# A change to a kernel

A Trainium2 kernel in raw Bass for eight cores. Each change is traced through the code before it is run; then its result is given, and at the end why.

## The inputs

From the reference program:

~~~python
kernel_name = 'mk_seq_postln_d1_jaxref_r8_e93d8a'
~~~

The reference program's inputs, by name, type and shape, before any split over the cores:

~~~text
L0_attn_x: float32 [2, 2048, 128]
L0_attn_W_in: float32 [128, 512]
L0_attn_conv_w: float32 [256, 1, 4]
L0_attn_conv_b: float32 [256]
L0_attn_W_x: float32 [256, 33]
L0_attn_A_log: float32 [256, 16]
L0_attn_D_param: float32 [256]
L0_attn_dt_bias: float32 [256]
L0_attn_W_out: float32 [256, 128]
L0_ffn_w_gate: float32 [352, 128]
L0_ffn_w_up: float32 [352, 128]
L0_ffn_w_down: float32 [128, 352]
~~~

## The kernel

This version passes the check below. Parts that the changes do not touch are left out, as marked.

~~~python
from contextlib import ExitStack
import concourse.bass as bass
from concourse import mybir
F32 = mybir.dt.float32
BF16 = mybir.dt.bfloat16
ALU = mybir.AluOpType
ACT = mybir.ActivationFunctionType
AX_X = mybir.AxisListType.X
P = 128
DM = 128
NH = 2
DI = NH * P
NS = 16
NTAP = 4
HALO = NTAP - 1
FI = 352
FJ = -(-FI // P)
FP = FJ * P
QB = 16
# ... lines 20 to 26 left out
T = 512
N_PRE_T = 3 * T
LEN = (T, 2 * T, T)
N_PRE = len(LEN) - 1
SEG = N_PRE
OFF = tuple(sum(LEN[:c]) for c in range(N_PRE + 1))
PIECES = tuple(n // T for n in LEN)
ALL_T = sum(LEN)
TT = T // P
GROUPS = tuple((t, t + 1) for t in range(TT))
Q_FIRST = tuple(lo * FI // QB for lo, _ in GROUPS)
VEC_STATES = ((0, 2, 5, 7, 9, 12, 14), (1, 3, 7, 10, 14))
# ... lines 39 to 58 left out
AT_TURN = 14
FFN_ORDER = (0, 1, 2, 0, 0, 3, 0, 1, 0, 1, 0, 1, 0, 2, 0, 2, 1, 2, 0, 1, 0, 1, 1, 2, 3, 2, 3, 2, 3, 2, 1, 3,
             1, 3, 3, 3, 2, 0, 2, 3, 0, 3, 0, 0, 0, 1, 1, 0, 1, 0, 2, 1, 2, 1, 3, 2, 3, 1, 2, 1, 2, 3, 3, 3,
             2, 2, 3, 3, 0, 1, 0, 1, 2, 2, 3, 3, 2, 3)
N_WEIGHT = 8
N_WIDE = N_WEIGHT // 2
N_BROW = 2
N_CROW = 3
# ... lines 67 to 73 stand in the diff
ROWS = N_SPLIT * 2 * NS
LOOK = 2
LAG = 2
WARM_UP = 12
WARM_FIR = 14
WARM_X = (16, 0, 0, 0)
WARM_H = (4, 2, 2, 0)
QSTEPS = 8
Q_ABS = 5
PACK = {}
for _name, _width in (("conv_b", NH), ("taps", NH * NTAP), ("dt_bias", NH), ("D", NH), ("valid", N_PRE_T // T), ("A_log", NH * NS),
                      ("W_x", NH * (2 * NS + 1)), ("eye", P), ("pick", 2 * NS)):
    PACK[_name] = (sum(w for _, w in PACK.values()), _width)
PACK_COLS = sum(w for _, w in PACK.values())
def is_vec(c, s):
    return s in VEC_STATES[c]
def drives(c, s, half=NH - 1):
    done = sum(t < s + (half == NH - 1) for t in VEC_STATES[c]) * PIECES[c]
    return sum(len(VEC_STATES[b]) * PIECES[b] for b in range(c)) + done + (half < NH - 1)
def weighed(c, s, half=NH - 1):
    done = sum(t not in VEC_STATES[c] for t in range(s + (half == NH - 1))) * PIECES[c]
    return sum((NS - len(VEC_STATES[b])) * PIECES[b] for b in range(c)) + done + (half < NH - 1)
# ... lines 96 to 102 stand in the diff
    return max(((b, t) for b in range(N_PRE) for t in VEC_STATES[b] if (b, t) < (c, s)), default=None)
def mamba_ffn_program(nc, x_pre, x_seg, x_rows, pack, taps, w_in_d, w_out_d, w_ffn, out):
    ctx = ExitStack()
    with ctx:
        def sb(name, shape, dt=F32):
            return ctx.enter_context(nc.sbuf_tensor(name, shape, dt))
        def bank(name):
            return ctx.enter_context(nc.psum_tensor(name, [P, T], F32))
        def sem(name):
            return ctx.enter_context(nc.semaphore(name))
        packed = sb("packed", [P, PACK_COLS])
        def param(name, *shape):
            at, width = PACK[name]
            t = packed[:, at:at + width]
            return t.rearrange("p (h n) -> p h n", h=NH) if shape else t
        conv_bias, dt_b, d_skip, valid, ident, pick = (param(n) for n in ("conv_b", "dt_bias", "D", "valid", "eye", "pick"))
# ... lines 119 to 130 left out
        minus_half = sb("minus_half", [P, TT])
        eps = sb("eps", [P, TT])
# ... lines 133 to 136 left out
        pick_row = sb("pick_row", [ROWS, 2 * NS], BF16)
        neg_eye = sb("neg_eye", [(N_SPLIT - 1) * 2 * NS, 2 * NS], BF16)
        bc_rest = sb("bc_rest", [4 * NS, T])
        bc_parts = sb("bc_parts", [ROWS, ALL_T], BF16)
        dt = sb("dt", [P, NH, ALL_T])
        u = sb("u", [P, NH, ALL_T])
        lag = sb("lag", [P, NH, 1 + N_PRE_T])
        weight = sb("weight", [P, N_WEIGHT, NH * T])
# ... lines 145 to 150 stand in the diff
        stats = sb("stats", [P, 2, TT, 6])
        mean_var = sb("mean_var", [P, 2, TT, 2])
        rstd = sb("rstd", [P, 2, TT])
        shift = sb("shift", [P, 2, TT])
        x1 = sb("x1", [P, TT, DM])
        x1_q = sb("x1_q", [P, TT, DM])
        x1_qt = sb("x1_qt", [P, T])
        gate = sb("gate", [P, TT, FI])
        hid = sb("hid", [P, TT, FI])
        w_raw = gate[:, :, :].rearrange("p t f -> p (t f)")[:, 0:WCOLS]
        w_quant = hid[:, :, :].rearrange("p t f -> p (t f)")[:, 0:3 * FP]
        hid_q = sb("hid_q", [P, TT, FP])
        hid_qt = sb("hid_qt", [P, FJ, T])
        out_rows = sb("out_rows", [P, TT, DM])
        q_scale = sb("q_scale", [P, TT * FI // QB])
        q_inv = sb("q_inv", [P, TT * FI // QB])
        q_n = sb("q_n", [P, TT * FI])
        q_m = sb("q_m", [P, WCOLS])
        x_scale = sb("x_scale", [P, TT, DM // QB])
        x_mid = sb("x_mid", [P, TT, DM])
        def tokens(c, piece=None):
            if piece is None:
                return slice(OFF[c], OFF[c] + LEN[c])
            return slice(OFF[c] + piece * T, OFF[c] + (piece + 1) * T)
# ... lines 175 to 178 left out
        def c_row_at(s):
            return xc[:, 0, s % N_CROW * T:(s % N_CROW + 1) * T]
        def weight_at(c, s, half):
            if PIECES[c] == 2:
                return weight[:, s % N_WIDE * 2 + half]
            return weight[:, s % N_WEIGHT, half * T:(half + 1) * T]
        kd_banks = ctx.enter_context(nc.psum_tensor("kd_banks", [P, 4, T], F32))
        row_banks = ctx.enter_context(nc.psum_tensor("row_banks", [P, 4, T], F32))
        def wide(banks, first):
            return banks[:, first:first + 2].rearrange("p b t -> p (b t)")
        d_banks = kd_banks[:, 2:4]
        d_bank = [kd_banks[:, 2 + half] for half in range(NH)]
        b_bank = [row_banks[:, i] for i in range(4)]
        k_bank = [kd_banks[:, i] for i in range(2)]
        conv_bank = [k_bank, [wide(kd_banks, 0), wide(kd_banks, 2)], k_bank]
        fir_bank = [wide(kd_banks, 2), wide(kd_banks, 0)]
        r_bank = [k_bank[0], wide(kd_banks, 0), k_bank[0]]
        bc_bank = [k_bank[1], wide(kd_banks, 2), k_bank[1]]
        zero_bank = [b_bank[3], wide(kd_banks, 0)]
        drive_banks = [row_banks[:, 2:4], kd_banks[:, 2:4]]
        drive_wide = wide(kd_banks, 2)
        def piece_of(bank, piece):
# ... lines 201 to 209 stand in the diff
            return banks[:, first * n * P:(first + 1) * n * P]
        out_at = [tile_at(banks[0], g) for g, banks in enumerate(first_banks)]
        x_m_at = [tile_at(banks[0], g, 2) for g, banks in enumerate(first_banks)]
        turn_x_at = [tile_at(banks[0], g, 3) for g, banks in enumerate(first_banks)]
        gate_at = [[bank[:, 0:FI] for bank in banks] for banks in first_banks]
        up_at = [[bank[:, 0:FI] for bank in banks] for banks in second_banks]
        down_at = [tile_at(banks[0], g) for g, banks in enumerate(second_banks)]
        turn_h_at = [banks[0][:, 0:FP] for banks in first_banks]
        h_m_at = [banks[0][:, 0:FI] for banks in second_banks]
# ... lines 219 to 251 left out
        bc_ready = sem("bc_ready")
        v_ready = sem("v_ready")
        sp_exp = sem("sp_exp")
        sp_ln = sem("sp_ln")
        dt_ready = sem("dt_ready")
        lag_ready = sem("lag_ready")
        u_ready = sem("u_ready")
        b_rep = sem("b_rep")
        drive_done = sem("drive_done")
        w_ready = sem("w_ready")
# ... lines 262 to 267 stand in the diff
        b_row_ready = sem("b_row_ready")
        pdrive_ready = sem("pdrive_ready")
        c_ready = sem("c_ready")
        h_ready = sem("h_ready")
        prod_ready = sem("prod_ready")
        v_prod_ready = sem("v_prod_ready")
        summed = sem("summed")
        y_ready = sem("y_ready")
        out_done = sem("out_done")
        bn = [[sem(f"bn{i}_{p}") for p in range(len(GROUPS))] for i in range(2)]
        mv = [[sem(f"mv{i}_{p}") for p in range(len(GROUPS))] for i in range(2)]
        var = [[sem(f"var{i}_{p}") for p in range(len(GROUPS))] for i in range(2)]
        shift_ready = [[sem(f"shift_ready{i}_{p}") for p in range(len(GROUPS))] for i in range(2)]
        rstd_ready = [[sem(f"rstd_ready{i}_{p}") for p in range(len(GROUPS))] for i in range(2)]
        normed = [[sem(f"normed{i}_{p}") for p in range(len(GROUPS))] for i in range(2)]
# ... lines 283 to 298 stand in the diff
        @block.sync
        def _(sp):
            first = T + HALO
            sp.dma_start(pre_t[:, 0:first], x_pre[:, 0:first]).then_inc(first_loaded, 16)
            for half in reversed(range(NH)):
                at = slice(half * P, (half + 1) * P)
                sp.dma_start(taps_bc[:, at, :], taps[:, at, :].broadcast_to([P, P, NTAP])).then_inc(taps_loaded[half], 16)
                if half == 1:
                    sp.dma_start(pre_t[:, first:], x_pre[:, first:]).then_inc(pre_loaded, 16)
# ... lines 308 to 312 left out
            for (lo, hi), last_norm in zip(GROUPS, normed[1]):
# ... lines 314 to 316 left out
            sp.wait_ge(stored, 16 * len(GROUPS))
        @block.tensor
        def _(pe):
            mm, turn = nc.tensor.matmul, nc.tensor.transpose
            def conv(c, half, piece, taps):
                if piece == 0 and taps[0] == 0:
                    if c == 1 and half == 0:
                        pe.wait_ge(dt_ready, NH)
                        pe.wait_ge(bc_ready, 1)
# ... lines 326 to 330 left out
                    if c == SEG:
                        pe.wait_ge(x_loaded, 32)
                        pe.wait_ge(lag_ready, N_PRE * NH)
                for tap in taps:
                    if c == SEG:
                        moving = seg_t[:, tap:tap + T]
                    else:
                        first = OFF[c] + piece * T + HALO - tap
                        moving = pre_t[:, first:first + T]
                    last = mm(piece_of(conv_bank[c][half], piece), w_conv[:, tap, half * P:(half + 1) * P], moving,
                              start=tap == 0, stop=tap == NTAP - 1)
                if taps[-1] + 1 == NTAP and piece + 1 == PIECES[c]:
                    last.then_inc(conv_done[half], 1)
            def project(half):
                bank = fir_bank[half]
                mm(bank[:, 0:T], w_in[:, half * P:(half + 1) * P], pre_t[:, 0:T], start=True, stop=True)
                mm(bank[:, T:T + HALO], w_in[:, half * P:(half + 1) * P], pre_t[:, T:T + HALO],
                   start=True, stop=True).then_inc(projected, 1)
            def z(half):
                pe.wait_ge(acc_done, sums(*last_vec(1, AT_Z + 1)))
                mm(d_bank[half], w_in[:, DI + half * P:DI + (half + 1) * P], seg_t[:, HALO:HALO + T],
                   start=True, stop=True).then_inc(z_done, 1)
            def r(c, piece):
# ... lines 354 to 356 left out
                for half in range(NH):
                    last = mm(piece_of(r_bank[c], piece), w_x[:, half, 2 * NS:2 * NS + 1].broadcast_to([P, P]),
                              xc[:, half, tokens(c, piece)], start=half == 0, stop=half == NH - 1)
                last.then_inc(r_done, 1)
            def bc(c, piece):
# ... lines 362 to 364 left out
                for half in range(NH):
                    by = w_x[:, half, 0:2 * NS] if c == SEG else w_valid[:, OFF[c] // T + piece, half]
                    last = mm(piece_of(bc_bank[c], piece)[0:2 * NS], by, xc[:, half, tokens(c, piece)],
                              start=half == 0, stop=half == NH - 1)
                last.then_inc(bc_done, 1)
            def less(c, part):
# ... lines 371 to 374 left out
                for piece in range(PIECES[c]):
                    last = mm(piece_of(bc_bank[c], piece)[0:2 * NS], neg_eye[taken, :], bc_parts[taken, tokens(c, piece)],
                              start=False, stop=True, skip_group_check=True)
                last.then_inc(rest_done, 1)
            def row_read(c, s):
                if is_vec(c, s):
                    pe.wait_ge(drive_done, drives(c, s))
                else:
                    pe.wait_ge(acc_done, sums(c, s))
            def stay_warm(bank, products):
                last = None
                for _ in range(products):
                    last = mm(bank, zeros[:, 0:P], zeros[:, 0:bank.shape[-1]], start=True, stop=True)
                return last
            def zero_r():
                pe.wait_ge(dt_ready, 2 * NH)
                for piece in range(PIECES[1]):
                    last = stay_warm(piece_of(zero_bank[1], piece), 1)
                last.then_inc(d_zeroed, 1)
            def row(c, s):
                if s == 0:
                    pe.wait_ge(bc_ready, c + 1)
                if (c, s) == (0, 0):
                    pe.wait_ge(pick_ready, 1)
                if s >= N_BROW:
                    row_read(c, s - N_BROW)
                if (c, s) == (1, 0):
                    pe.wait_ge(acc_done, sums(*last_vec(1, 0)))
                if (c, s) == (1, 1):
                    row_read(0, NS - 2)
                    row_read(0, NS - 1)
                for piece in range(PIECES[c]):
# ... lines 407 to 418 stand in the diff
                    last = turn(k_bank[n % 2][:, j * P:(j + 1) * P],
                                w_quant[:, (n * FJ + j) * P:(n * FJ + j + 1) * P], ident)
                last.then_inc(w_turned, 1)
            pe.wait_ge(zeros_ready, 1)
            stay_warm(zero_bank[0], WARM_UP).then_inc(d_zeroed, 1)
            pe.wait_ge(first_loaded, 16)
            pe.wait_ge(w_loaded, 16)
            for half in range(NH):
                project(half)
            stay_warm(b_bank[0], WARM_FIR)
# ... lines 429 to 431 left out
            for s in range(N_BROW):
                row(0, s)
            conv(1, 1, 1, range(NTAP))
            for s in range(NS):
                if s + N_BROW < NS:
                    row(0, s + N_BROW)
# ... lines 438 to 450 left out
            for s in range(NS):
                if s + N_BROW < NS:
                    row(1, s + N_BROW)
                if s == AT_SEG_TAPS: conv(SEG, 0, 0, range(0, 2))
                if s == AT_SEG_TAPS + 1: conv(SEG, 0, 0, range(2, 4))
                if s == AT_SEG_TAPS + 2: conv(SEG, 1, 0, range(0, 2))
                if s == AT_SEG_TAPS + 3: conv(SEG, 1, 0, range(2, 4))
                if s == AT_Z:
                    z(0)
                    z(1)
                if s == AT_R[1]: r(SEG, 0)
# ... lines 462 to 482 stand in the diff
                for half in range(NH):
                    mm(y_bank[half][:, :], skip_diag[:, half], xc[:, half, tokens(SEG)], start=True, stop=False)
            def add(s, half):
                if (s, half) in V_PROD:
                    pe.wait_ge(v_prod_ready, V_PROD.index((s, half)) + 1)
                else:
                    pe.wait_ge(prod_ready, NH * s + half + 1)
                mm(y_bank[half][:, :], ident, prod_at(s, half), start=False,
                   stop=s == NS - 1).then_inc(summed, 1)
            def out_proj(g):
                pe.wait_ge(y_ready, g + 1)
                pe.wait_ge(h_ready, NH * NS)
                pe.wait_ge(c_ready, NS)
                mm(out_at[g], ident, x_res[:, g], start=True, stop=False)
                for half in range(NH):
                    last = mm(out_at[g], y_gated[:, half, g * P:(g + 1) * P], w_out[:, half], start=False,
                              stop=half == NH - 1)
                last.then_inc(out_done, 1)
            def turn_qx(g):
                lo, hi = GROUPS[g]
# ... lines 503 to 520 stand in the diff
                       start=True, stop=True).then_inc(up_done, 1)
            def add_x1(g):
                pe.wait_ge(normed[0][g], 1)
                mm(down_at[g], ident, x1[:, g], start=True, stop=False)
            def turn_qh(g):
# ... lines 526 to 541 stand in the diff
                    seg_rows(s + LOOK)
                if s >= LAG:
                    for half in range(NH):
                        add(s - LAG, half)
            for s in range(NS - LAG, NS):
                for half in range(NH):
                    add(s, half)
            pe.wait_ge(res_loaded, 16)
            for g in range(len(GROUPS)):
                out_proj(g)
            pe.wait_ge(y_ready, len(GROUPS))
            stay_warm(second_banks[-1][-1][:, :], WARM_X[0])
# ... lines 554 to 565 left out
            for g in range(len(GROUPS)):
                pe.wait_ge(hid_ready[g], 1)
                stay_warm(turn_h_at[g], WARM_H[g])
# ... lines 569 to 579 left out
        def _(act):
            fn = nc.scalar.activation
# ... lines 582 to 586 left out
            def negative_a():
                fn(a_neg[:, :, :], a_log, ACT.Exp).then_inc(a_done, 1)
                act.wait_ge(a_done, 1)
                nc.scalar.mul(a_neg[:, :, :], a_neg[:, :, :], -1.0).then_inc(a_done, 1)
            def first_tap(half):
                act.wait_ge(loaded, 16)
                act.wait_ge(projected, half + 1)
                fn(xc[:, half, tokens(0)], fir_bank[half][:, HALO:HALO + T], ACT.Identity,
                   scale=fir_taps[:, half, 0:1]).then_inc(fir[half], 1)
            def silu_first(half):
                act.wait_ge(fir[half], NTAP)
                x = xc[:, half, tokens(0)]
                fn(x, x, ACT.Silu, bias=conv_bias[:, half:half + 1]).then_inc(xc_ready, 1)
            def silu_x(c, half):
                act.wait_ge(conv_done[half], c)
                fn(xc[:, half, tokens(c)], conv_bank[c][half], ACT.Silu, bias=conv_bias[:, half:half + 1]).then_inc(xc_ready, 1)
            def silu_of_z(half):
                act.wait_ge(z_done, half + 1)
                fn(silu_z[:, half], d_bank[half], ACT.Silu).then_inc(z_ready, 1)
            def take_bc(c, part):
                if part == 0:
                    act.wait_ge(bc_done, sum(PIECES[0:c + 1]))
                else:
# ... lines 610 to 615 stand in the diff
                fn(e, e, ACT.Exp).then_inc(sp_exp, 1)
            def log_of(c, half):
                act.wait_ge(sp_exp, c * NH + half + 1)
                e = dt[:, half, tokens(c)]
                fn(e, e, ACT.Ln, bias=1.0).then_inc(sp_ln, 1)
            def log_exp(c):
                exp_of(c, 0)
                exp_of(c, 1)
                log_of(c, 0)
                log_of(c, 1)
            def weights(c, s):
# ... lines 627 to 632 left out
                for half in range(NH):
                    if s == 0:
                        act.wait_ge(lag_ready, c * NH + half + 1)
                    fn(weight_at(c, s, half), lag[:, half, tokens(c)], ACT.Exp,
                       scale=a_neg[:, half, s:s + 1]).then_inc(w_ready, 1)
            def keep_weights(n):
                act.wait_ge(w_turned, n + 1)
                to = (gate_t[:, :], up_t[:, :], down_t[:, :, :].rearrange("p j d -> p (j d)"))[n]
                nc.scalar.copy(to, k_bank[n % 2][:, 0:FP]).then_inc(w_kept, 1)
# ... lines 642 to 646 left out
            nc.scalar.copy(pick_row[:, :], pick[0:ROWS, :]).then_inc(pick_ready, 1)
# ... lines 648 to 651 left out
            nc.scalar.copy(bc_parts[2 * NS:4 * NS, tokens(0)], bc_rest[2 * NS:4 * NS, 0:LEN[0]]).then_inc(bc_mid, 1)
            log_of(0, 1)
            act.wait_ge(wq, WQ_ABS - 1)
            fn(q_m[:, 0:WCOLS], q_n[:, 0:WCOLS], ACT.Abs, scale=MAGIC).then_inc(wq, 1)
            act.wait_ge(a_done, 2)
            for c in range(N_PRE):
                for s in range(NS):
                    weights(c, s)
                    n = c + 1
                    if s == AT_SILU[c]:
                        silu_x(n, 0)
                        silu_x(n, 1)
                        if n == SEG:
                            silu_of_z(0)
                            silu_of_z(1)
# ... lines 667 to 672 stand in the diff
            def seg_step(s):
                if s == 0:
                    act.wait_ge(dt_ready, (SEG + 1) * NH)
                if s < N_WEIGHT:
                    act.wait_ge(acc_done, sums(N_PRE - 1, NS - N_WIDE + s // 2))
                else:
                    act.wait_ge(h_ready, NH * (s - N_WEIGHT + 1))
# ... lines 680 to 699 stand in the diff
                if which == 0:
                    act.wait_ge(centred[g], 1)
                rows, to = ((out_at, x1), (down_at, out_rows))[which]
                fn(to[:, g], rows[g], ACT.Identity, bias=shift[:, which, g:g + 1],
                   scale=rstd[:, which, g:g + 1]).then_inc(normed[which][g], 1)
            def magnitude(q, n, to):
                act.wait_ge(q, Q_ABS - 1)
                fn(to, n, ACT.Abs, scale=MAGIC).then_inc(q, 1)
            def abs_x(g):
                at = slice(Q_FIRST[g] * QB, Q_FIRST[g] * QB + DM)
                magnitude(qx[g], q_n[:, at], x_m_at[g])
            def abs_h(g):
# ... lines 712 to 738 stand in the diff
            abs_x(0)
            norm_apply(1, 0)
            abs_x(1)
            keep_qx(0)
            norm_apply(2, 0)
            abs_x(2)
            silu_gate(0)
            norm_apply(3, 0)
# ... lines 747 to 763 left out
        def quantise(engine, ops, step, q, src, width, dst, first, magnitude, by):
            blocks = width // QB
            n_ = q_n[:, first * QB:(first + blocks) * QB]
            scale, inv = (t[:, first:first + blocks] for t in (q_scale, q_inv))
            def spread(t):
                return t.unsqueeze(2).broadcast_to([P, blocks, QB])
# ... lines 770 to 773 left out
            if step == 1:
                ops.tensor_reduce(scale, by_block(src), AX_X, ALU.max, apply_absolute_value=True).then_inc(q, 1)
            if step == 2:
                ops.tensor_scalar(scale, scale, 1.0 / 6.0, 1e-12, ALU.mult, ALU.max).then_inc(q, 1)
            if step == 3:
                ops.reciprocal(inv, scale).then_inc(q, 1)
# ... lines 780 to 788 left out
        def quantise_hid(engine, ops, g, step):
            if step == 1:
                engine.wait_ge(hid_ready[g], 1)
            first = Q_FIRST[g]
            quantise(engine, ops, step, qh[g], hid[:, g], FI,
                     hid_q[:, g, 0:FI].rearrange("p (b k) -> p b k", k=QB), first, h_m_at[g],
                     q_scale[:, first:first + FI // QB])
# ... lines 796 to 804 left out
        def by_weight_block(t):
            return t[:, 0:WCOLS // QB].unsqueeze(2).broadcast_to([P, WCOLS // QB, QB])
        @block.vector
        def _(vec):
            V = nc.vector
            def clamp(c):
                vec.wait_ge(r_done, sum(PIECES[0:c + 1]))
                for half in range(NH):
                    V.tensor_scalar(dt[:, half, tokens(c)], r_bank[c], dt_b[:, half:half + 1], LOGIT_MAX,
                                    ALU.add, ALU.min).then_inc(v_ready, 1)
            def softplus(c, half):
                vec.wait_ge(sp_ln, c * NH + half + 1)
                V.scalar_tensor_tensor(dt[:, half, tokens(c)], r_bank[c], dt_b[:, half:half + 1],
                                       dt[:, half, tokens(c)], ALU.add, ALU.max).then_inc(dt_ready, 1)
            def run_lag(c, half):
# ... lines 820 to 825 left out
                V.tensor_tensor_scan(lag[:, half, 1 + OFF[c]:1 + OFF[c] + LEN[c]], zero_bank[c],
                                     dt[:, half, tokens(c)], lag[:, half, OFF[c]:OFF[c] + 1],
                                     ALU.max, ALU.add).then_inc(lag_ready, 1)
            def drive_step(c, s, half):
                if half == 0:
                    vec.wait_ge(b_rep, c * NS + s + 1)
                    vec.wait_ge(u_ready, c + 1)
                    if (c, s) == (0, VEC_STATES[0][0]):
                        vec.wait_ge(lag_ready, NH)
                    elif (c, s) == (1, VEC_STATES[1][0]):
                        vec.wait_ge(bc_ready, 2)
# ... lines 837 to 840 left out
                if PIECES[c] == 1:
                    row = row_bank(c, s).unsqueeze(1).broadcast_to([P, NH, T])
                    V.tensor_tensor(drive_banks[c], u[:, :, tokens(c)], row, ALU.mult).then_inc(drive_done, 1)
                else:
                    if half == 1:
                        vec.wait_ge(acc_done, sums(c, s, 0))
                    V.tensor_tensor(drive_wide, u[:, half, tokens(c)], row_bank(c, s),
                                    ALU.mult).then_inc(drive_done, 1)
            def sum_half(c, s, half):
# ... lines 850 to 857 left out
                w = weight_at(c, s, half)
                V.scalar_tensor_tensor(w, w, 1.0, by, ALU.mult, ALU.mult,
                                       accum_out=acc[:, c, half, s:s + 1]).then_inc(acc_done, 1)
            def first_state():
                vec.wait_ge(acc_done, NH * NS * N_PRE)
                V.tensor_tensor(h0[:, :, :], acc[:, 0], acc[:, 1], ALU.add).then_inc(h0_step, 1)
            def seg_drive_step(s, half):
# ... lines 865 to 874 stand in the diff
                    vec.wait_ge(h0_step, 1)
                if s >= N_H:
                    vec.wait_ge(prod_ready, NH * (s - N_H) + half + 1)
                vec.wait_ge(w_ready, sums(SEG, s, half))
# ... lines 879 to 884 stand in the diff
                V.tensor_tensor_scan(h_at(s, half), w, drive,
                                     h0[:, half, s:s + 1], ALU.mult, ALU.add).then_inc(h_ready, 1)
            def weigh_h(s, half):
                vec.wait_ge(c_ready, s + 1)
                vec.wait_ge(h_ready, NH * s + half + 1)
                vec.wait_ge(summed, NH * (s - N_PROD + 1))
                V.tensor_tensor(prod_at(s, half), h_at(s, half), c_row_at(s), ALU.mult).then_inc(v_prod_ready, 1)
            def gate_y(g):
                vec.wait_ge(summed, NH * NS)
                vec.wait_ge(z_ready, NH)
                at = slice(GROUPS[g][0] * P, GROUPS[g][1] * P)
                V.tensor_tensor(y_gated[:, :, at], y_banks[:, :, at], silu_z[:, :, at], ALU.mult).then_inc(y_ready, 1)
            def norm_stats(g, which):
# ... lines 898 to 904 stand in the diff
                for t in range(*GROUPS[g]):
                    last = V.bn_aggr(mean_var[:, which, t], stats[:, which, t])
                last.then_inc(mv[which][g], 1)
            def centre(g):
                vec.wait_ge(mv[0][g], 1)
                V.tensor_scalar(x_mid[:, g], out_at[g], mean_var[:, 0, g, 0:1], None, ALU.subtract).then_inc(centred[g], 1)
            def norm_apply_last(g):
                vec.wait_ge(rstd_ready[1][g], 1)
                V.tensor_scalar(out_rows[:, g], down_at[g], mean_var[:, 1, g, 0:1], rstd[:, 1, g:g + 1],
                                ALU.subtract, ALU.mult).then_inc(normed[1][g], 1)
            def hidden(g, t):
                vec.wait_ge(up_done, t + 1)
                vec.wait_ge(gate_ready[t], 1)
                V.tensor_tensor(hid[:, t], gate[:, t], up_at[g][t - GROUPS[g][0]], ALU.mult).then_inc(hid_ready[t], 1)
            def ffn_step(g, step):
# ... lines 920 to 923 left out
                if 4 <= step < 8: quantise_x1(vec, V, g, step - 3)
                if 8 <= step < 10: quantise_x1(vec, V, g, step - 2)
                if step == 10: hidden(g, g)
                if 11 <= step < 15: quantise_hid(vec, V, g, step - 10)
                if 15 <= step < 17: quantise_hid(vec, V, g, step - 9)
# ... lines 929 to 931 left out
            V.memset(lag[:, :, 0:1], 0.0).then_inc(lag0_ready, 1)
            vec.wait_ge(loaded, 16)
            for half in range(NH):
                vec.wait_ge(projected, half + 1)
                x = xc[:, half, tokens(0)]
                for tap in range(NTAP):
                    moved = fir_bank[half][:, HALO - tap:HALO - tap + T]
                    by = fir_taps[:, half, tap:tap + 1]
                    if tap > 0:
                        vec.wait_ge(fir[half], tap)
                        V.scalar_tensor_tensor(x, moved, by, x, ALU.mult, ALU.add).then_inc(fir[half], 1)
                    elif half == 0:
                        V.tensor_scalar(x, moved, by, None, ALU.mult).then_inc(fir[half], 1)
# ... lines 945 to 947 left out
            V.tensor_reduce(w_scale, weight_blocks(w_raw), AX_X, ALU.max, apply_absolute_value=True).then_inc(wq, 1)
            vec.wait_ge(wq, 1)
            V.tensor_scalar(w_scale, w_scale, 1.0 / 6.0, 1e-12, ALU.mult, ALU.max).then_inc(wq, 1)
            vec.wait_ge(wq, 2)
            V.reciprocal(w_inv, w_scale).then_inc(wq, 1)
            vec.wait_ge(wq, 3)
            V.tensor_scalar(w_inv, w_inv, SHRINK, None, ALU.mult).then_inc(wq, 1)
            clamp(0)
            high, mid, low = (bc_parts[n * 2 * NS:(n + 1) * 2 * NS, tokens(0)] for n in range(N_SPLIT))
            rest = bc_rest[2 * NS:4 * NS, 0:LEN[0]]
            vec.wait_ge(bc_done, 1)
            V.tensor_copy(high, k_bank[1][0:2 * NS, 0:LEN[0]]).then_inc(bc_part, 1)
            vec.wait_ge(bc_part, 1)
            V.tensor_tensor(rest, k_bank[1][0:2 * NS, 0:LEN[0]], high, ALU.subtract).then_inc(bc_high, 1)
            softplus(0, 0)
            vec.wait_ge(bc_mid, 1)
            V.tensor_tensor(low, rest, mid, ALU.subtract).then_inc(bc_ready, 1)
# ... lines 965 to 980 left out
            for s in range(NS):
# ... lines 982 to 984 left out
                elif s + 1 < NS and is_vec(1, s + 1):
                    drive_step(1, s + 1, 0)
                sum_half(1, s, 1)
                if s == AT_CLAMP[1]: clamp(SEG)
                if s == AT_SOFTPLUS[1]:
                    softplus(SEG, 0)
                    softplus(SEG, 1)
            for half in range(NH):
                seg_drive_step(0, half)
            first_state()
# ... lines 995 to 1001 stand in the diff
                weigh_h(s, half)
            reached = [0] * len(GROUPS)
            for g in FFN_ORDER:
                ffn_step(g, reached[g])
                reached[g] += 1
        @block.gpsimd
        def _(pool):
            G = nc.gpsimd
# ... lines 1010 to 1014 left out
            def dt_times_x(c):
                pool.wait_ge(dt_ready, (c + 1) * NH)
                pool.wait_ge(xc_ready, (c + 1) * NH)
                to, step, x = (t[:, :, tokens(c)] for t in (u, dt, xc))
                G.tensor_tensor(to, step, x, ALU.mult).then_inc(u_ready, 1)
# ... lines 1020 to 1025 left out
            def round_weights(done):
                pool.wait_ge(wq, done)
# ... lines 1028 to 1032 left out
            def weigh_u(c, s):
                pool.wait_ge(u_ready, c + 1)
                if PIECES[c] == 1:
                    pool.wait_ge(w_ready, sums(c, s))
                    w = weight[:, s % N_WEIGHT].rearrange("p (h t) -> p h t", h=NH)
                    G.tensor_tensor(w, w, u[:, :, tokens(c)], ALU.mult).then_inc(z_weighted, 1)
                    return
                for half in range(NH):
                    pool.wait_ge(w_ready, sums(c, s, half))
                    w = weight_at(c, s, half)
                    G.tensor_tensor(w, w, u[:, half, tokens(c)], ALU.mult).then_inc(z_weighted, 1)
            def weigh_h(s, half):
                pool.wait_ge(c_ready, s + 1)
                pool.wait_ge(h_ready, NH * s + half + 1)
                if s >= N_PROD:
                    pool.wait_ge(summed, NH * (s - N_PROD) + half + 1)
                G.tensor_tensor(prod_at(s, half), h_at(s, half), c_row_at(s), ALU.mult).then_inc(prod_ready, 1)
            def drive_own(s):
                n = pool_drives(s)
                pool.wait_ge(u_ready, SEG + 1)
                pool.wait_ge(b_row_ready, n)
                if n > 2:
                    pool.wait_ge(h_ready, NH * (POOL_DRIVES[n - 3] + 1))
                row = b_row[:, (n - 1) % 2].unsqueeze(1).broadcast_to([P, NH, T])
                G.tensor_tensor(pool_drive[:, n % 2], u[:, :, tokens(SEG)], row, ALU.mult).then_inc(pdrive_ready, 1)
            def inverse_deviation(g, which):
                lo, hi = GROUPS[g]
# ... lines 1060 to 1070 left out
            for n in range(N_PRE_T // T):
                last = G.tensor_scalar(w_valid[:, n], w_x[:, :, 0:2 * NS], valid[:, n:n + 1], None, ALU.mult)
            last.then_inc(w_valid_ready, 1)
            for half in reversed(range(NH)):
                pool.wait_ge(w_loaded, 16)
                pool.wait_ge(taps_loaded[half], 16)
                at = slice(half * P, (half + 1) * P)
                for tap in range(NTAP):
                    last = G.tensor_tensor(w_conv[:, tap, at], w_in[:, at], taps_bc[:, at, tap], ALU.mult)
                last.then_inc(wc_ready, 1)
            for half in range(NH):
                last = G.tensor_scalar(skip_diag[:, half], ident, d_skip[:, half:half + 1], None, ALU.mult)
            last.then_inc(skip_ready, 1)
# ... lines 1084 to 1086 left out
            for c in range(N_PRE):
# ... lines 1088 to 1095 left out
            if 1 in POOL_DRIVES: drive_own(1)
            for s in range(NS):
                if s + DRIVE_EARLY in POOL_DRIVES:
# ... lines 1099 to 1119 left out
            for g in range(len(GROUPS)):
                quantise_hid(pool, G, g, QSTEPS)
            for g in range(len(GROUPS)):
# ... lines 1123 to 1173 left out
~~~

## The check

Each version is built for the chip and then run in the instruction-level simulator with its race detector on. The run must end, and the outputs must be finite and agree with the reference within bounds. A version can fail by a data race, a semaphore race, a deadlock, NaN or inf, wrong values, a read of memory that it has not written, or a refusal by the build. The simulator fills memory that was never written with NaN and refuses most reads of bytes that still belong to an earlier tile.

## Change 1, to the kernel above

~~~diff
--- before.py
+++ after.py
@@ -67,7 +67,11 @@
 N_PROD = 3
 N_H = 3
 V_PROD = ((NS - 1, 1),)
-POOL_DRIVES = (2, 5, 9, 14)
+POOL_DRIVES = (4, 8, 12)
+TURN_DRIVES = (3, 5, 7, 9, 11, 13, 15)
+TURN_EARLY = 2
+AT_TURN_B = 13
+AT_KEEP_B = 15
 DRIVE_EARLY = 2
 B_EARLY = 2
 N_SPLIT = 3
@@ -96,7 +100,11 @@
 def sums(c, s, half=NH - 1):
     return NH * (c * NS + s) + half + 1
 def seg_drives(s, half=NH - 1):
-    return NH * sum(t not in POOL_DRIVES for t in range(s)) + (half + 1) * (s not in POOL_DRIVES)
+    return NH * sum(in_place(t) for t in range(s)) + (half + 1) * in_place(s)
+def in_place(s):
+    return s not in POOL_DRIVES and s not in TURN_DRIVES
+def turn_drives(s):
+    return sum(t < s for t in TURN_DRIVES)
 def pool_drives(s):
     return sum(t <= s for t in POOL_DRIVES)
 def last_vec(c, s):
@@ -145,6 +153,9 @@
         acc = sb("acc", [P, N_PRE, NH, NS])
         h0 = sb("h0", [P, NH, NS])
         b_row = sb("b_row", [P, 2, T])
+        b_tokens = sb("b_tokens", [P, TT, NS])
+        u_tokens = sb("u_tokens", [P, TT, NH, P])
+        u_scaled = sb("u_scaled", [P, 2, TT, NH, P])
         pool_drive = sb("pool_drive", [P, 2, NH, T])
         y_gated = sb("y_gated", [P, NH, T])
         x_res = sb("x_res", [P, TT, DM])
@@ -201,9 +212,13 @@
             return bank[:, piece * T:(piece + 1) * T]
         def row_bank(c, s):
             return wide(row_banks, (s + 1) % N_BROW * 2) if PIECES[c] == 2 else b_bank[s % N_BROW]
-        seg_b_bank, seg_c_bank = b_bank[2:4], b_bank[0:2]
+        turned_bank, c_bank = b_bank[2:4], b_bank[0]
+        u_turn_bank = b_bank[2]
+        b_tokens_bank = k_bank[1][:, 0:TT * NS]
+        def seg_b_bank(s):
+            return b_bank[3 if s == 0 else 1]
         y_bank, y_banks = k_bank, kd_banks[:, 0:2]
-        tile_first, tile_second = (*d_bank, *seg_c_bank), (*seg_b_bank, *k_bank)
+        tile_first, tile_second = (*d_bank, *b_bank[0:2]), (*b_bank[2:4], *k_bank)
         first_banks, second_banks = ([banks[lo:hi] for lo, hi in GROUPS] for banks in (tile_first, tile_second))
         def tile_at(banks, g, first=0):
             n = GROUPS[g][1] - GROUPS[g][0]
@@ -262,6 +277,12 @@
         z_weighted = sem("z_weighted")
         acc_done = sem("acc_done")
         h0_step = sem("h0_step")
+        b_turned = sem("b_turned")
+        b_kept = sem("b_kept")
+        u_turned = sem("u_turned")
+        u_kept = sem("u_kept")
+        u_scaled_ready = sem("u_scaled_ready")
+        drive_turned = sem("drive_turned")
         sb_rep = sem("sb_rep")
         sc_rep = sem("sc_rep")
         sdrive_ready = sem("sdrive_ready")
@@ -283,16 +304,16 @@
         centred = [sem(f"centred{p}") for p in range(len(GROUPS))]
         x_scaled = [sem(f"x_scaled{p}") for p in range(len(GROUPS))]
         qx = [sem(f"qx{p}") for p in range(len(GROUPS))]
-        qx_turned = [sem(f"qx_turned{p}") for p in range(len(GROUPS))]
-        qxt = [sem(f"qxt{p}") for p in range(len(GROUPS))]
+        qx_turned = sem("qx_turned")
+        qxt = sem("qxt")
         gate_done = sem("gate_done")
         gate_ready = [sem(f"gate_ready{t}") for t in range(TT)]
         up_done = sem("up_done")
         hid_ready = [sem(f"hid_ready{t}") for t in range(TT)]
         qh = [sem(f"qh{p}") for p in range(len(GROUPS))]
-        qh_turned = [sem(f"qh_turned{p}") for p in range(len(GROUPS))]
-        qht = [sem(f"qht{p}") for p in range(len(GROUPS))]
-        down_done = [sem(f"down_done{p}") for p in range(len(GROUPS))]
+        qh_turned = sem("qh_turned")
+        qht = sem("qht")
+        down_done = sem("down_done")
         stored = sem("stored")
         n_ffn_loads = 2
         block = ctx.enter_context(nc.Block())
@@ -407,12 +428,19 @@
                     last = mm(piece_of(row_bank(c, s), piece), pick_row[:, s:s + 1].broadcast_to([ROWS, P]),
                               bc_parts[:, tokens(c, piece)], start=True, stop=True)
                 last.then_inc(b_rep, 1)
+            def turn_b():
+                pe.wait_ge(bc_ready, SEG + 1)
+                for tile in range(TT):
+                    last = mm(b_tokens_bank[:, tile * NS:(tile + 1) * NS],
+                              bc_parts[:, OFF[SEG] + tile * P:OFF[SEG] + (tile + 1) * P], pick_row[:, 0:NS],
+                              start=True, stop=True)
+                last.then_inc(b_turned, 1)
             def turn_weights(n):
                 pe.wait_ge(wq, WQ_STEPS)
                 if n == 0:
                     pe.wait_ge(dt_ready, (SEG + 1) * NH)
                 if n == 1:
-                    pe.wait_ge(bc_ready, SEG + 1)
+                    pe.wait_ge(b_kept, 1)
                 if n == 2:
                     pe.wait_ge(w_kept, 1)
                 for j in range(FJ):
@@ -462,21 +490,53 @@
                 if s == AT_BC[1]: bc(SEG, 0)
                 if s == AT_LESS[1]: less(SEG, 1)
                 if s == AT_LESS2[1]: less(SEG, 2)
+                if s == AT_TURN_B: turn_b()
                 if s == AT_TURN:
                     for part in range(3):
                         turn_weights(part)
+            def turn_u(half):
+                pe.wait_ge(u_ready, SEG + 1)
+                if half == 0:
+                    row_read(N_PRE - 1, NS - 2)
+                else:
+                    pe.wait_ge(u_kept, half)
+                for tile in range(TT):
+                    last = turn(u_turn_bank[:, tile * P:(tile + 1) * P],
+                                u[:, half, OFF[SEG] + tile * P:OFF[SEG] + (tile + 1) * P], ident)
+                last.then_inc(u_turned, 1)
+            def turn_drive(s):
+                n = turn_drives(s)
+                pe.wait_ge(u_scaled_ready, n + 1)
+                if n == 0:
+                    pe.wait_ge(u_kept, NH)
+                    pe.wait_ge(sdrive_ready, seg_drives(0))
+                for half in range(NH):
+                    if n > 0:
+                        pe.wait_ge(h_ready, NH * TURN_DRIVES[n - 1] + half + 1)
+                    for tile in range(TT):
+                        last = turn(turned_bank[half][:, tile * P:(tile + 1) * P], u_scaled[:, n % 2, tile, half], ident)
+                    last.then_inc(drive_turned, 1)
+            def b_row_read(s):
+                if s in POOL_DRIVES:
+                    pe.wait_ge(b_row_ready, pool_drives(s))
+                else:
+                    pe.wait_ge(sdrive_ready, seg_drives(s))
             def seg_rows(s):
-                for banks, first, at, done in ((seg_b_bank, 0, s, sb_rep), (seg_c_bank, 2, NS + s, sc_rep)):
+                if s in TURN_DRIVES:
+                    turn_drive(s)
+                else:
                     if s < 2:
-                        row_read(N_PRE - 1, NS - N_BROW + first // 2)
-                    elif first == 2:
-                        pe.wait_ge(c_ready, s - 1)
-                    elif s - 2 in POOL_DRIVES:
-                        pe.wait_ge(b_row_ready, pool_drives(s - 2))
+                        row_read(N_PRE - 1, NS - 2 + s)
                     else:
-                        pe.wait_ge(sdrive_ready, seg_drives(s - 2))
-                    mm(banks[s % 2], pick_row[:, at:at + 1].broadcast_to([ROWS, P]), bc_parts[:, tokens(SEG)],
-                       start=True, stop=True).then_inc(done, 1)
+                        b_row_read(max(t for t in range(s) if t not in TURN_DRIVES))
+                    mm(seg_b_bank(s), pick_row[:, s:s + 1].broadcast_to([ROWS, P]), bc_parts[:, tokens(SEG)],
+                       start=True, stop=True).then_inc(sb_rep, 1)
+                if s == 0:
+                    row_read(N_PRE - 1, NS - 1)
+                else:
+                    pe.wait_ge(c_ready, s)
+                mm(c_bank, pick_row[:, NS + s:NS + s + 1].broadcast_to([ROWS, P]), bc_parts[:, tokens(SEG)],
+                   start=True, stop=True).then_inc(sc_rep, 1)
             def skip():
                 pe.wait_ge(w_kept, 3)
                 pe.wait_ge(skip_ready, 1)
@@ -503,18 +563,17 @@
                 pe.wait_ge(qx[g], QSTEPS)
                 for t in range(lo, hi):
                     last = turn(turn_x_at[g][:, (t - lo) * P:(t - lo + 1) * P], x1_q[:, t], ident)
-                last.then_inc(qx_turned[g], 1)
+                last.then_inc(qx_turned, 1)
             def gate_proj(g):
                 lo, hi = GROUPS[g]
-                pe.wait_ge(qxt[g], 1)
+                pe.wait_ge(qxt, g + 1)
                 pe.wait_ge(normed[0][g], hi - lo)
                 for t in range(lo, hi):
                     mm(gate_at[g][t - lo], x1_qt[:, t * P:(t + 1) * P], gate_t[:, 0:FI],
                        start=True, stop=True).then_inc(gate_done, 1)
             def up_proj(g):
                 lo, hi = GROUPS[g]
-                pe.wait_ge(sdrive_ready, seg_drives(NS - 1))
-                pe.wait_ge(b_row_ready, len(POOL_DRIVES))
+                pe.wait_ge(h_ready, NH * NS)
                 pe.wait_ge(y_ready, len(GROUPS))
                 for t in range(lo, hi):
                     mm(up_at[g][t - lo], x1_qt[:, t * P:(t + 1) * P], up_t[:, 0:FI],
@@ -526,16 +585,18 @@
                 pe.wait_ge(qh[g], QSTEPS)
                 for j in range(FJ):
                     last = turn(turn_h_at[g][:, j * P:(j + 1) * P], hid_q[:, g, j * P:(j + 1) * P], ident)
-                last.then_inc(qh_turned[g], 1)
+                last.then_inc(qh_turned, 1)
             def down(g):
-                pe.wait_ge(qht[g], 1)
+                pe.wait_ge(qht, g + 1)
                 for j in range(FJ):
                     last = mm(down_at[g], hid_qt[:, j, g * P:(g + 1) * P], down_t[:, j], start=False, stop=j == FJ - 1)
-                last.then_inc(down_done[g], 1)
+                last.then_inc(down_done, 1)
             pe.wait_ge(bc_ready, SEG + 1)
-            for s in range(LOOK):
-                seg_rows(s)
+            seg_rows(0)
+            turn_u(0)
+            seg_rows(1)
             skip()
+            turn_u(1)
             pe.wait_ge(ffn_loaded, 16 * n_ffn_loads)
             for s in range(NS):
                 if s + LOOK < NS:
@@ -610,6 +671,9 @@
                     act.wait_ge(rest_done, (c - 1) * (N_SPLIT - 1) + part)
                 nc.scalar.copy(bc_parts[part * 2 * NS:(part + 1) * 2 * NS, tokens(c)],
                                bc_bank[c][0:2 * NS]).then_inc(bc_part if part < N_SPLIT - 1 else bc_ready, 1)
+            def keep_b():
+                act.wait_ge(b_turned, 1)
+                nc.scalar.copy(b_tokens[:, :, :].rearrange("p t n -> p (t n)"), b_tokens_bank).then_inc(b_kept, 1)
             def exp_of(c, half):
                 act.wait_ge(v_ready, c * NH + half + 1)
                 e = dt[:, half, tokens(c)]
@@ -667,6 +731,7 @@
                         exp_tables()
                     if s == AT_DT[c]:
                         log_exp(n)
+                    if c == 1 and s == AT_KEEP_B: keep_b()
                     if s == AT_HIGH[c]: take_bc(n, 0)
                     if s == AT_MID[c]: take_bc(n, 1)
                     if s == AT_THIRD[c]: take_bc(n, 2)
@@ -680,20 +745,31 @@
                 for half in range(NH):
                     to = weight_at(SEG, s, half)
                     if s in POOL_DRIVES:
-                        act.wait_ge(h_ready, NH * (s - 1) + half + 1)
+                        act.wait_ge(h_ready, NH * max(t for t in range(s) if t not in TURN_DRIVES) + half + 1)
                         to = d_bank[half]
                     fn(to, dt[:, half, tokens(SEG)], ACT.Exp, scale=a_neg[:, half, s:s + 1]).then_inc(w_ready, 1)
             def take_b(s):
-                act.wait_ge(sb_rep, s + 1)
+                act.wait_ge(sb_rep, s + 1 - turn_drives(s))
                 n = pool_drives(s) - 1
                 if n >= 2:
                     act.wait_ge(pdrive_ready, n - 1)
-                nc.scalar.copy(b_row[:, n % 2], seg_b_bank[s % 2]).then_inc(b_row_ready, 1)
+                nc.scalar.copy(b_row[:, n % 2], seg_b_bank(s)).then_inc(b_row_ready, 1)
+            def keep_u(half):
+                act.wait_ge(u_turned, half + 1)
+                nc.scalar.copy(u_tokens[:, :, half], u_turn_bank.rearrange("p (t d) -> p t d", t=TT)).then_inc(u_kept, 1)
+            def scale_u(s):
+                n = turn_drives(s)
+                act.wait_ge(u_kept, NH)
+                if n >= 2:
+                    act.wait_ge(drive_turned, NH * (n - 1))
+                for tile in range(TT):
+                    last = fn(u_scaled[:, n % 2, tile], u_tokens[:, tile], ACT.Copy, scale=b_tokens[:, tile, s:s + 1])
+                last.then_inc(u_scaled_ready, 1)
             def take_c(s):
                 act.wait_ge(sc_rep, s + 1)
                 if s >= N_CROW:
                     act.wait_ge(prod_ready, NH * (s - N_CROW + 1))
-                nc.scalar.copy(c_row_at(s), seg_c_bank[s % 2][:, :]).then_inc(c_ready, 1)
+                nc.scalar.copy(c_row_at(s), c_bank).then_inc(c_ready, 1)
             def norm_apply(g, which):
                 act.wait_ge(rstd_ready[which][g], 1)
                 act.wait_ge(shift_ready[which][g], 1)
@@ -712,27 +788,29 @@
                 at = slice(Q_FIRST[g] * QB, Q_FIRST[g] * QB + FI)
                 magnitude(qh[g], q_n[:, at], h_m_at[g])
             def keep_qx(g):
-                act.wait_ge(qx_turned[g], 1)
-                nc.scalar.copy(x1_qt[:, g * P:(g + 1) * P], turn_x_at[g]).then_inc(qxt[g], 1)
+                act.wait_ge(qx_turned, g + 1)
+                nc.scalar.copy(x1_qt[:, g * P:(g + 1) * P], turn_x_at[g]).then_inc(qxt, 1)
             def silu_gate(g):
                 act.wait_ge(gate_done, g + 1)
                 fn(gate[:, g], gate_at[g][0], ACT.Silu).then_inc(gate_ready[g], 1)
             def keep_qh(g):
-                act.wait_ge(qh_turned[g], 1)
+                act.wait_ge(qh_turned, g + 1)
                 nc.scalar.copy(hid_qt[:, :, g * P:(g + 1) * P],
-                               turn_h_at[g].rearrange("p (j t) -> p j t", t=P)).then_inc(qht[g], 1)
+                               turn_h_at[g].rearrange("p (j t) -> p j t", t=P)).then_inc(qht, 1)
             seg_step(0)
             if 1 in POOL_DRIVES: take_b(1)
             seg_step(1)
+            keep_u(0)
             for part in range(3):
                 keep_weights(part)
+            take_c(0)
+            keep_u(1)
             for s in range(NS):
-                if s == 0:
-                    take_c(0)
                 if s >= 2:
                     take_c(s - 1)
                     seg_step(s)
                 if s + B_EARLY in POOL_DRIVES: take_b(s + B_EARLY)
+                if s + TURN_EARLY in TURN_DRIVES: scale_u(s + TURN_EARLY)
             nc.scalar.preload_act_table_set("silu_and_others")
             take_c(NS - 1)
             norm_apply(0, 0)
@@ -865,10 +943,10 @@
                 if s == 0 and half == 0:
                     vec.wait_ge(u_ready, SEG + 1)
                     vec.wait_ge(acc_done, sums(*last_vec(SEG, 0)))
-                vec.wait_ge(sb_rep, s + 1)
+                vec.wait_ge(sb_rep, s + 1 - turn_drives(s))
                 if s > 0:
                     vec.wait_ge(h_ready, NH * (s - 1) + half + 1)
-                V.tensor_tensor(d_bank[half], u[:, half, tokens(SEG)], seg_b_bank[s % 2],
+                V.tensor_tensor(d_bank[half], u[:, half, tokens(SEG)], seg_b_bank(s),
                                 ALU.mult).then_inc(sdrive_ready, 1)
             def scan_step(s, half):
                 if s == 0 and half == 0:
@@ -879,6 +957,9 @@
                 if s in POOL_DRIVES:
                     vec.wait_ge(pdrive_ready, pool_drives(s))
                     w, drive = d_bank[half], pool_drive[:, pool_drives(s) % 2, half]
+                elif s in TURN_DRIVES:
+                    vec.wait_ge(drive_turned, NH * turn_drives(s) + half + 1)
+                    w, drive = weight_at(SEG, s, half), turned_bank[half]
                 else:
                     vec.wait_ge(sdrive_ready, seg_drives(s, half))
                     w, drive = weight_at(SEG, s, half), d_bank[half]
@@ -898,7 +979,7 @@
                 if which == 0:
                     vec.wait_ge(out_done, g + 1)
                 else:
-                    vec.wait_ge(down_done[g], 1)
+                    vec.wait_ge(down_done, g + 1)
                 V.bn_stats(stats[:, which, g], (out_at, down_at)[which][g]).then_inc(bn[which][g], 1)
             def norm_aggregate(g, which):
                 vec.wait_ge(bn[which][g], 1)
@@ -995,7 +1076,7 @@
             for s in range(NS):
                 for half in range(NH):
                     scan_step(s, half)
-                if s + 1 < NS and s + 1 not in POOL_DRIVES:
+                if s + 1 < NS and in_place(s + 1):
                     for half in range(NH):
                         seg_drive_step(s + 1, half)
             for s, half in V_PROD:
~~~

### Trace

1. The hunks, in order.
 - Constants: POOL_DRIVES becomes (4, 8, 12), TURN_DRIVES is new, and so are TURN_EARLY, AT_TURN_B and AT_KEEP_B.
 - Helpers: `seg_drives` counts only in-place states (0, 1, 2, 6, 10, 14); `turn_drives` is added.
 - SBUF: `b_tokens`, `u_tokens` and `u_scaled` are added.
 - PSUM: C rows use only b_bank[0]; B rows use b_bank[3] for s=0, else b_bank[1]; turned drives use b_bank[2:4]; u transposes use b_bank[2]; B tokens use k_bank[1].
 - Semaphores: six are added; five per-group lists become single counters.
 - PE: `turn_b`, `turn_u`, `turn_drive`, a new `seg_rows`, new prologue order, `up_proj` waits on h_ready.
 - ACT: `keep_b`, `keep_u`, `scale_u`, changed `take_b`, `take_c`, `seg_step` and loop order.
 - Vector: drive sources and counts in `seg_drive_step` and `scan_step`, and `down_done`.

2. Space. The new buffers take 256 + 4096 + 8192 bytes per partition. Several allocations are left out, so the total cannot be formed. Printed semaphores fall by nine net (five lists of four become five, and six are added), so they do not grow.

3. `b_tokens`. `turn_b` multiplies `bc_parts[:, 128 tokens]` ([96,128], bf16) by `pick_row[:, 0:NS]` ([96,16]), giving [128,16] at columns 16·tile of k_bank[1]. Each of the four groups is a single matmul with start and stop, so clearing has_written bits harms nothing. Is k_bank[1] free? `pe.wait_ge(bc_ready, SEG + 1)` puts the last `take_bc` read first. `turn_weights(1)` overwrites the bank only after `b_kept` 1. Closed for memory.

4. Can `keep_b` lock up? ACT runs it at s=15 of c=1, before the `take_bc` lines of that step. PE runs `turn_b` at s=13 after `less`, and it needs bc_ready 3. If AT_THIRD[1] were 15, or AT_LESS2[1] were 14, this would hang. Those constants are left out, so nothing is concluded. All c=1 rows are issued by s=13 (`row(1, 15)`, ahead of `turn_b` in that step), so vector is not starved.

5. Handover of row banks. `row_bank(1, 14)` is banks 2 and 3, and `row_bank(1, 15)` is banks 0 and 1. B row 0 (bank 3) and `turn_u(0)` (bank 2) wait on `row_read(1, 14)`. C row 0 (bank 0) and B row 1 (bank 1) wait on `row_read(1, 15)`. These agree.

6. Prologue. PE: B0, C0, `turn_u(0)`, B1, then C1 waiting for c_ready 1, then `skip` (w_kept 3), then `turn_u(1)` (u_kept 1). ACT: `seg_step(0)`, `seg_step(1)`, `keep_u(0)`, three `keep_weights`, `take_c(0)`, `keep_u(1)`. `take_c(0)` needs only sc_rep 1, already issued by PE. `keep_u(1)` needs u_turned 2, which follows `skip`, whose w_kept 3 ACT has already given. No cycle here.

7. `scale_u` data. Does ACT read `b_tokens` before its own copy landed? `b_kept` gates PE's `turn_weights(1)`, which gives w_turned 2, which ACT's `keep_weights(1)` waits for. The write is therefore ordered through semaphores. `u_tokens` is covered by `act.wait_ge(u_kept, NH)`. Slot reuse at n=2 waits for drive_turned 2, both halves of drive 0. The Trainium skill (ScalarE: Activation LUTs) allows scale as a [128,1] pointer operand; it does not say whether Copy is restricted there.

8. Turned banks. For s=3, n=0: u_kept 2 releases bank 2 and sdrive_ready 2 releases bank 3 from in-place state 0. For s=5, n=1: h_ready 2·3+half+1 is exactly the scan of state 3 in that half. The scan waits for drive_turned 2·0+half+1. Correct.

9. B row counts. sb_rep after each `seg_rows`: s=0 gives 1, s=1 gives 2, s=2 gives 3, s=3 gives none, s=4 gives 4. `take_b(4)` asks for 4+1−turn_drives(4) = 5−1 = 4. The number is right; whether it can be reached in order depends on the main loop.

10. PE main loop. s=0 runs `seg_rows(2)`: B2 waits sdrive_ready 4 (states 0 and 1), then C2 waits c_ready 2. s=1 runs `seg_rows(3)`: `turn_drive(3)`, then C3 under `pe.wait_ge(c_ready, s)`, that is c_ready 3. Only at s=2 does `seg_rows(4)` issue B4, the fourth sb_rep.

11. ACT main loop. c_ready is 1 after the prologue. s=0 does nothing. s=1 runs `scale_u(3)`, since 1+TURN_EARLY=3. s=2 runs `take_c(1)` (c_ready becomes 2), then `seg_step(2)`, then `if s + B_EARLY in POOL_DRIVES: take_b(s + B_EARLY)`, that is `take_b(4)`, waiting for sb_rep 4. `take_c(2)`, the third c_ready, comes only at s=3.

12. Do steps 10 and 11 close a cycle? PE stands in front of C3 until c_ready is 3. ACT gives that third increment in `take_c(2)`, behind `take_b(4)`. `take_b(4)` needs B4, which PE issues after C3. Neither instruction sequence can pass the other's wait. No other printed instruction increments sb_rep or c_ready.

13. Could the wait counts allow one more row? The old code had two C banks and waited `c_ready, s - 1`, so C3 needed only 2. Its first pool state in the loop was 5: `take_b(5)` followed `take_c(2)`, and `seg_rows(4)` needed 3. The single `c_bank` raises the need by one, while `take_b` still runs B_EARLY=2 ahead. C3 really must wait, since it overwrites C2, unread until `take_c(2)`. The cycle stands, independent of timing.

14. Remaining places. `scan_step` for pool states waits pdrive_ready; `seg_step(4)` would wait h_ready of state 2, the last d_bank reader before 4, which is consistent. `up_proj` waiting for h_ready 32 covers turned banks 2 and 3, and y_ready covers k_bank. `out_proj` has h_ready 32 and c_ready 16, covering banks 0 and 1. The merged counters each have one producing engine; their call order on PE is partly left out.

15. Weighing. The layouts, bank handovers and counts close, while the constants in step 4 stay unseen. The fault of step 12 is certain on every schedule and is met near segment state 3: PE waits for c_ready 3, ACT waits for sb_rep 4, and vector and Pool then run dry. The forecast is a deadlock, before any output is stored.

Verdict before the run: it deadlocks (chance of passing: 3 in 100).

### Result

The version deadlocked.

~~~text
DeadlockException: Deadlock detected!
simulate(): machine quiescent with 26 timeline(s) still parked — deadlock:
  core 0 I-1331: parked on SemWait { wait: SyncWait { sync_type: semaphore, id: 155, ant_name: Some("sb_rep"), wait_mode: sem_ge_imm, wait_value: Some(1), wait_reg: None }, receive_overhead_ns: 7 }
  core 0 I-1786: parked on SemWait { wait: SyncWait { sync_type: semaphore, id: 160, ant_name: Some("c_ready"), wait_mode: sem_ge_imm, wait_value: Some(1), wait_reg: None }, receive_overhead_ns: 8 }
  core 0 I-282: parked on SemWait { wait: SyncWait { sync_type: semaphore, id: 118, ant_name: Some("w_kept"), wait_mode: sem_ge_imm, wait_value: Some(1), wait_reg: None }, receive_overhead_ns: 29 }
  core 0 I-62: parked on SemWait { wait: SyncWait { sync_type: semaphore, id: 211, ant_name: Some("normed1_0"), wait_mode: sem_ge_imm, wait_value: Some(1), wait_reg: None }, receive_overhead_ns: 0 }
  core 0 I-794: parked on SemWait { wait: SyncWait { sync_type: semaphore, id: 151, ant_name: Some("u_turned"), wait_mode: sem_ge_imm, wait_value: Some(1), wait_reg: None }, receive_overhead_ns: 8 }
[cut]
~~~

## Trying a fix

The printed part of the message, which is cut, parks w_kept 1, u_turned 1, sb_rep 1 and c_ready 1. The w_kept wait is the tensor engine's in `turn_weights(2)`, called at `AT_TURN`; u_turned 1 is the Scalar engine's in the added `keep_u(0)`, placed before the `keep_weights` loop. `turn_u(0)` comes after `turn_weights(2)` on the tensor engine, so neither wait can end. Vector's sb_rep 1 and Pool's c_ready 1 only follow. Step 6 missed this cycle. A repair must give all of w_kept before asking for u_turned, so the loop moves ahead. Step 12 names a second cycle, hidden behind the first: `take_b(4)` before `take_c(2)`, with B4 behind C3. As C row k needs `take_c(k - 1)`, and `seg_rows` puts B row p behind C row p-1, in this order a B row may be taken only one state early. `B_EARLY = 1` supplies that for states 4, 8 and 12 and keeps the single C bank.

~~~diff
--- before.py
+++ after.py
@@ -74,5 +74,5 @@
 AT_KEEP_B = 15
 DRIVE_EARLY = 2
-B_EARLY = 2
+B_EARLY = 1
 N_SPLIT = 3
 ROWS = N_SPLIT * 2 * NS
@@ -801,7 +801,7 @@
             if 1 in POOL_DRIVES: take_b(1)
             seg_step(1)
-            keep_u(0)
             for part in range(3):
                 keep_weights(part)
+            keep_u(0)
             take_c(0)
             keep_u(1)
~~~

The weight copies need only the turned weights, so the tensor engine reaches `turn_u(0)`. For pool state p, `take_b(p)` now follows `take_c(p - 2)`, which releases C row p-1 and then B row p. Pool's early drive waits longer, but products up to p-3 are already made, enough for that `take_c`. No buffer or count changes. The left-out Pool loop, the call order behind the merged counters and a hidden race remain as risks; they seem moderate. Chance of passing: 80 in 100.

The patched version passed the check.

The run confirms that both edits together pass the check; the patched version was not run on a chip. Neither edit was run alone, so the need for `B_EARLY = 1` rests on the printed code, not on a run. The patch cures the fault and gives up one state of the B copy's head start. The forecast's "products up to p-3 are already made" is a guess at the left-out Pool loop. The sentence that a repair must give all of w_kept before asking for u_turned is too strict: ahead of `turn_u(0)` the tensor engine waits only for w_kept 1, so by the printed code `keep_u(0)` could already follow `keep_weights(0)`. Only the wait in `skip`, ahead of `turn_u(1)`, needs w_kept 3.

## Why change 1 failed

The rule comes from the code: instructions of one engine behind an unmet wait do not run, so waits across two queues must not form a cycle. In the kernel before the change no wait on a later tensor-engine product stood before `keep_weights`.

The second cycle, which no run showed, follows the same rule: what ACT awaits before `take_c(k)` must be issued by PE before it waits for that `c_ready` count. Before the change, two C banks and `c_ready, s - 1` let a B row go out two states early.

A chip would hang too: the Trainium skill (Debugging Trainium Hangs) lists an unsatisfiable set of semaphore waits as a cause.

The trace in hindsight. The forecast was right, but by a wrong cause. Step 12 decided it with a cycle that the code does hold, but that the run never reached: it stopped before segment row 0.

Step 6 is false: "No cycle here". It starts the tensor engine's queue at B0 and leaves out `turn_weights(2)`, which stands ahead. Its clause "whose w_kept 3 ACT has already given" holds for `keep_u(1)` only, a call that ACT never reaches.

Step 15 is false: "is met near segment state 3".

Step 13 is false: "Its first pool state in the loop was 5". It was 2, through `take_b(2)` at s=0.

Step 4's doubt about left-out constants is settled: PE got past `b_kept` 1 to its wait for `w_kept` 1, so `keep_b` completed. In the patched version neither cycle is left.

To carry over. When a wait is put ahead of existing work on one engine's queue, list every earlier wait on the producing engine's queue, including those in an earlier loop, and check that none needs, directly or through another engine, the work now standing behind it.
